# A change to a kernel

A Trainium2 kernel in raw Bass for eight cores. Each change is traced through the code before it is run; then its result is given, and at the end why.

## The inputs

From the reference program:

~~~python
kernel_name = 'mk_dlrm_tower_d1_rec_r8_9a5cf5'
~~~

The reference program's inputs, by name, type and shape, before any split over the cores:

~~~text
dense_ctx: float32 [512, 16]
ids: int32 [512, 48]
tbl_0: float32 [125000, 32]
tbl_1: float32 [1250, 32]
tbl_2: float32 [1000, 32]
tbl_3: float32 [1000, 32]
tbl_4: float32 [125000, 32]
tbl_5: float32 [1250, 32]
tbl_6: float32 [1250, 32]
tbl_7: float32 [1250, 32]
tbl_8: float32 [1250, 32]
tbl_9: float32 [12500, 32]
tbl_10: float32 [1000, 32]
tbl_11: float32 [1250, 32]
tbl_12: float32 [1250, 32]
tbl_13: float32 [1250, 32]
tbl_14: float32 [1000, 32]
tbl_15: float32 [12500, 32]
tbl_16: float32 [12500, 32]
tbl_17: float32 [125000, 32]
tbl_18: float32 [1000, 32]
tbl_19: float32 [12500, 32]
tbl_20: float32 [125000, 32]
tbl_21: float32 [125000, 32]
tbl_22: float32 [12500, 32]
tbl_23: float32 [1250, 32]
tbl_24: float32 [1000, 32]
tbl_25: float32 [1000, 32]
tbl_26: float32 [1000, 32]
tbl_27: float32 [12500, 32]
tbl_28: float32 [1000, 32]
tbl_29: float32 [12500, 32]
tbl_30: float32 [1250, 32]
tbl_31: float32 [125000, 32]
tbl_32: float32 [1250, 32]
tbl_33: float32 [12500, 32]
tbl_34: float32 [1250, 32]
tbl_35: float32 [1000, 32]
tbl_36: float32 [1250, 32]
tbl_37: float32 [12500, 32]
tbl_38: float32 [1250, 32]
tbl_39: float32 [1250, 32]
tbl_40: float32 [1000, 32]
tbl_41: float32 [1000, 32]
tbl_42: float32 [12500, 32]
tbl_43: float32 [1000, 32]
tbl_44: float32 [12500, 32]
tbl_45: float32 [1000, 32]
tbl_46: float32 [1250, 32]
tbl_47: float32 [1000, 32]
W_top1: float32 [208, 512]
b_top1: float32 [512]
W_top2: float32 [512, 256]
b_top2: float32 [256]
W_top3: float32 [256, 1]
L0_rec_W0: float32 [2304, 128]
L0_rec_b0: float32 [128]
L0_rec_W1: float32 [3072, 128]
L0_rec_b1: float32 [128]
~~~

## The kernel

This version passes the check below. Parts that the changes do not touch are left out, as marked.

~~~python
from collections import namedtuple
from contextlib import ExitStack
import numpy as np
import concourse.bass as bass
from concourse import mybir
F32 = mybir.dt.float32
F32R = mybir.dt.float32r
F16 = mybir.dt.float16
I32 = mybir.dt.int32
ALU = mybir.AluOpType
ACT = mybir.ActivationFunctionType
AX_X = mybir.AxisListType.X
CORES = 8
NF, K = 48, 32
BATCH = 512 // CORES
C0, HID = 128, 64
N = 512
TB = N // K
TILES = BATCH // TB
NB = 6
NG = 16
NJ1 = HID // NG
HALF = N // 2
N1, N2, ND = 512, 256, 16
M1, M2 = N1 // 128, N2 // 128
O_ROW = 64
LANES0 = O_ROW + NF
X0_ROWS = [slice(0, O_ROW), slice(O_ROW, LANES0)]
GATHERS0 = TB // 2
QUARTER = HALF // 2
FPG = 128 // TB
GATHERS = NF // FPG
IDS = GATHERS0 + (TILES - 1) * GATHERS
XLO = 64
XROWS = XLO + NF
COVER = [
# ... lines 37 to 54 left out
CH0, CH1 = sum(NI0), NB * NJ1
SEL_A1, SEL_A0, SEL_B = 0, NJ1, NJ1 + 2
NSEL = SEL_B + NB
W_LOTS = [[slice(0, NB), slice(NB, CH0)], [slice(NB * j, NB * (j + 1)) for j in range(NJ1)]]
B_PARTS = [(0, 3), (3, NB)]
WARM_UP = 11
Step = namedtuple("Step", "q layer tile j half D P F")
def make_steps():
    plan = [
        (0, 0, 0, 0, 2, 0, 4), (0, 0, 1, 0, 2, 0, 2), (0, 0, 0, 1, 0, 3, 3), (0, 0, 1, 1, 0, 2, 2),
        (1, 0, 0, 0, 0, 3, 3), (1, 0, 1, 0, 0, 3, 3), (1, 0, 0, 1, 0, 3, 3), (1, 0, 1, 1, 0, 3, 3),
    ]
    layer_1 = [
        [None, None, (1, 3, 2), (1, 3, 2)],
        [(1, 3, 2), (1, 3, 2), (2, 3, 1), (1, 3, 2)],
        [(0, 4, 2), (1, 4, 1), (2, 3, 1), (0, 4, 2)],
        [(0, 4, 2), (1, 4, 1), (2, 3, 1), (2, 2, 2)],
    ]
    layer_0 = [(1, 3, 2), (1, 2, 1)]
    for t, kinds in enumerate(layer_1):
        if t:
            plan += [(1, t, j, None, *kinds[j]) for j in range(2)]
        if t < TILES - 1:
            plan += [(0, t + 1, j, None, *layer_0[j]) for j in range(2)]
        plan += [(1, t, j, None, *kinds[j]) for j in range(2, NJ1)]
    return [Step(q, *p) for q, p in enumerate(plan)]
STEPS = make_steps()
for _s in STEPS:
    assert _s.F >= 1 and _s.D + _s.P + _s.F == (NB if _s.layer else NI0[_s.j])
assert not STEPS[0].P
D_MOST, P_MOST, F_MOST = 2, 4, 2
DEPTH = 3
CP_DEPTH = 2
GATHERS_FIRST = 2
GATHER_AFTER = (3, 5, 7, 7, 9, 10, 11, 12, 13, 15)
assert GATHERS_FIRST + len(GATHER_AFTER) == (TILES - 2) * GATHERS
SPLIT_LOTS = [[slice(lot.start, lot.stop - min(s.F for s in STEPS if (s.layer, s.j) == (layer, j)))
               for j, lot in enumerate(lots)] for layer, lots in enumerate(W_LOTS)]
def find(layer, tile, j, half=None):
    return next(s for s in STEPS if (s.layer, s.tile, s.j) == (layer, tile, j) and s.half in (None, half))
def before(kind, q):
    return sum({"D": s.D, "P": s.P, "F": s.F}[kind] for s in STEPS[:max(q, 0)])
def steps_with(kind, q):
    return sum({"D": s.D, "P": s.P}[kind] > 0 for s in STEPS[:max(q + 1, 0)])
def lots_of(count):
    return [slice(i, min(i + 2, count)) for i in range(0, count, 2)]
def product_lots(s):
    return lots_of(s.P) if s.P == P_MOST else [slice(0, s.P)]
def cols(s):
    return (0, N) if s.half is None else (s.half * HALF, HALF)
def closes(s):
    return s.j == (NJ1 - 1 if s.layer else len(NI0) - 1)
A_DEPTH = 3
RELU_AFTER = NJ1 - 2
MAKE = {s.q: (s.q - A_DEPTH, 0) for s in STEPS}
MAKE[find(0, 0, 1, 1).q] = (0, 2)
MAKE[find(1, 0, 0, 0).q] = (find(0, 0, 0, 1).q, 5)
MAKE[find(0, 1, 0).q] = (find(1, 0, 0, 1).q, 2)
MAKE[find(1, 0, 0, 1).q] = (find(1, 0, 0, 0).q, 5)
for _t in range(2, TILES):
    MAKE[find(0, _t, 0).q] = (find(1, _t - 1, 0).q, 4)
for _t in range(1, TILES):
    MAKE[find(1, _t, 0).q] = (find(1, _t - 1, NJ1 - 2).q, 5)
for _s in STEPS[A_DEPTH + 1:]:
    MAKE[_s.q] = max(MAKE[_s.q], MAKE[_s.q - 1])
SPLIT_X_AFTER = {2: find(1, 0, 2), 3: find(1, 1, 3)}
def pair_lanes():
    rows = np.full((2, CH0, 128), -1)
    done = set()
    for j in range(2):
        for i in range(NI0[j]):
            for big_f in range(len(COVER)):
                for lane, g in enumerate(COVER[big_f][j]):
                    f = NB * big_f + i
                    if (min(f, g), max(f, g)) in done:
                        continue
                    done.add((min(f, g), max(f, g)))
                    rows[0, NB * j + i, NG * big_f + lane] = f * NF + g
                    if f != g:
                        rows[1, NB * j + i, NG * big_f + lane] = g * NF + f
    assert len(done) == NF * (NF + 1) // 2
    return rows
def selections():
    a0 = np.zeros((128, 2, 128), np.float32)
    a1 = np.zeros((128, NJ1, 128), np.float32)
    b = np.zeros((128, NB, 128), np.float32)
    for lane in range(128):
        big_f, big_g = divmod(lane, NG)
        for j in range(2):
            g = COVER[big_f][j][big_g]
            a0[[g, XLO + g], j, lane] = 1
        for j in range(NJ1):
            a1[[NJ1 * big_g + j, HID + NJ1 * big_g + j], j, lane] = 1
        for i in range(NB):
            b[[NB * big_f + i, O_ROW + NB * big_f + i], i, lane] = 1
    return np.concatenate([a1, a0, b], axis=1).reshape(128, -1).astype(np.float16)
def tower_kernel(nc, tables, ids, select, w0_fg, w0_gf, w1, bias, dense_t, wt1, bt1, wt2, bt2, wt3, y):
    with ExitStack() as ctx:
        def sb(name, shape, dt):
            return ctx.enter_context(nc.sbuf_tensor(name, shape, dt))
        def bank(name):
            return ctx.enter_context(nc.psum_tensor(name, [128, N], F32))
        def sem(name):
            return ctx.enter_context(nc.semaphore(name))
        ids_and_bases = sb("ids_and_bases", [128, 2, IDS], I32)
        rows = sb("rows", [128, IDS], I32)
        x0 = sb("x0", [128, HALF], F32)
        gathered = sb("gathered", [128, TILES - 1, GATHERS * K], F32)
        gathered_parts = sb("gathered_parts", [128, TILES - 1, 2, GATHERS * K], F32R)
        x_dram = [nc.dram_tensor(f"x_{t}", (GATHERS, FPG, TB, K), F32, kind="Internal").ap() for t in range(TILES)]
        parts_dram = [nc.dram_tensor(f"x_parts_{t}", (2, GATHERS, FPG, TB, K), F32, kind="Internal").ap()
                      for t in range(TILES)]
        x_stack = sb("x_stack", [128, 2, N], F32R)
        k_stack = sb("k_stack", [128, N], F32R)
        sel = sb("sel", [128, SEL_B, 128], F32R)
        B = sb("B", [128, 2, NB, N], F32)
        c_p = sb("c_p", [128, CP_DEPTH, P_MOST * N], F32)
        c_f = sb("c_f", [128, DEPTH, F_MOST * N], F32)
        hi_p = sb("hi_p", [128, DEPTH, P_MOST * N], F32R)
        lo_p = sb("lo_p", [128, DEPTH, P_MOST * N], F32R)
        hi_d = sb("hi_d", [128, DEPTH, D_MOST * N], F32R)
        lo_d = sb("lo_d", [128, DEPTH, D_MOST * N], F32R)
        w_full = [sb("w0_full", [128, CH0, C0], F32), sb("w1_full", [128, CH1, C0], F32)]
        w_hi = [sb("w0_hi", [128, CH0, C0], F32R), sb("w1_hi", [128, CH1, C0], F32R)]
        w_lo = [sb("w0_lo", [128, CH0, C0], F32R), sb("w1_lo", [128, CH1, C0], F32R)]
        biases = sb("biases", [128, 2 + M1 + M2], F32)
        r0 = sb("r0", [128, N], F32)
        r1 = sb("r1", [128, N], F32)
        s0 = sb("s0", [128, BATCH], F32)
# ... lines 184 to 197 left out
        A = [bank(f"A_{i}") for i in range(A_DEPTH)]
        c_d = [bank("c_d_even"), bank("c_d_odd")]
# ... lines 200 to 204 left out
        def sums_of(s):
            c, n = cols(s)
            if s.layer and s.tile == TILES - 1:
                return [(z[:, 0:HALF], slice(half * HALF, (half + 1) * HALF)) for half, z in enumerate((z1[1], z0))]
            if s.layer:
                return [(z1[s.tile % 2][:, c:c + n], slice(0, n))]
            return [((z1[1] if s.half == 1 else z0)[:, c:c + n], slice(0, n))]
        def part(buffer, s, count, depth=DEPTH):
            n = cols(s)[1]
            return buffer[:, s.q % depth, 0:count * n].rearrange("p (c n) -> p c n", n=n)
# ... lines 215 to 220 left out
        dense_in = sem("dense_in")
# ... lines 222 to 227 left out
        gather_done = [sem(f"gather_done_{t}") for t in range(TILES)]
        x_hi = sem("x_hi")
        x_lo = sem("x_lo")
        x_raw_out = [sem(f"x_raw_out_{t}") for t in range(TILES)]
        x_out = [sem(f"x_out_{t}") for t in range(TILES)]
        x_in = [sem(f"x_in_{t}") for t in range(TILES)]
        B_in = [[sem(f"B_in_{t}_{p}") for p in range(len(B_PARTS))] for t in range(TILES)]
        zeroed = sem("zeroed")
        x0_zeroed = sem("x0_zeroed")
        sel_b0_ready = sem("sel_b0_ready")
# ... lines 238 to 241 left out
        A_ready = sem("A_ready")
        prod_d = sem("prod_d")
        prod_p = sem("prod_p")
        prod_f = sem("prod_f")
# ... lines 246 to 248 left out
        lo_p_ready = sem("lo_p_ready")
# ... lines 250 to 265 left out
        block = ctx.enter_context(nc.Block())
        def relus_before(tile, half=None):
            return (half or 0) if tile == 0 else tile + 1
        def wait_summed(eng, s):
            assert s.P or s.D
            if s.P:
                eng.wait_ge(used_p, steps_with("P", s.q))
            else:
                eng.wait_ge(used_d, steps_with("D", s.q))
        def wait_f_free(eng, s):
            if s.q >= DEPTH:
                eng.wait_ge(used_f, s.q - DEPTH + 1)
        def wait_d_free(eng, s):
            if steps_with("D", s.q - DEPTH):
                eng.wait_ge(used_d, steps_with("D", s.q - DEPTH))
        def wait_p_free(eng, s):
            if steps_with("P", s.q - DEPTH):
                eng.wait_ge(used_p, steps_with("P", s.q - DEPTH))
        @block.sync
        def _(sp):
            sp.dma_start(ids_and_bases[:], ids.rearrange("p (h i) -> p h i", h=2)).then_inc(ids_in, 16)
            sp.dma_start(sel_raw, select.rearrange("p (s l) -> p s l", s=NSEL)).then_inc(sel_in, 16)
            for j, lot in enumerate(W_LOTS[0]):
                sp.dma_start(w_full[0][:, lot, :], w0_fg[:, lot, :]).then_inc(w0_in[j], 16)
                sp.dma_start(gf_raw[:, lot, :], w0_gf[:, lot, :]).then_inc(w0_in[j], 16)
            sp.dma_start(biases[:, 0:2], bias).then_inc(bias_in, 16)
            for j, lot in enumerate(W_LOTS[1]):
                if j in (1, 2):
                    sp.wait_ge(x0_in[j - 1], 16 * (GATHERS0 // 2))
                sp.dma_start(w_full[1][:, lot, :], w1[:, lot, :]).then_inc(w1_in[j], 16)
            def send_x(t):
                sp.wait_ge(gather_done[t], 16 * GATHERS)
                sp.dma_start(x_dram[t].rearrange("j f b k -> (f b) j k"),
                             gathered[:, t - 1, :].rearrange("p (j k) -> p j k", k=K)).then_inc(x_raw_out[t], 16)
            def send_parts(t):
                sp.wait_ge(x_lo, t)
                sp.dma_start(parts_dram[t].rearrange("h j f b k -> (f b) (h j) k"),
                             gathered_parts[:, t - 1, :, :].rearrange("p h (j k) -> p (h j) k", k=K)
                             .bitcast(F32)).then_inc(x_out[t], 16)
            def load_stack(t):
                if t >= 3:
                    sp.wait_ge(A_ready, find(0, t - 2, 1).q + 1)
                sp.wait_ge(zeroed, 1)
                sp.wait_ge(x_out[t], 16)
                for h, row in enumerate((0, XLO)):
                    sp.dma_start(x_stack[row:row + NF, t % 2, :].bitcast(F32),
                                 parts_dram[t][h].rearrange("j f b k -> (j f) (b k)")).then_inc(x_in[t], 16)
            def load_B(t, p):
                lo, hi = B_PARTS[p]
                sp.wait_ge(x_raw_out[t], 16)
                if t >= 2:
                    sp.wait_ge(prod_f, find(1, t - 2, NJ1 - 1).q + 1)
                sp.dma_start(B[:, t % 2, lo:hi, :], x_dram[t].rearrange("j f b k -> (j f) (b k)")
                             .rearrange("(F o i) n -> F o i n", i=NB, o=1)[:, :, lo:hi, :]
                             .to_broadcast([NF // NB, NG, hi - lo, N])).then_inc(B_in[t][p], 16)
            def place(t):
                send_x(t)
                send_parts(t)
                load_B(t, 0)
                load_stack(t)
                load_B(t, 1)
            place(1)
            sp.dma_start(s0[0:ND, :], dense_t).then_inc(dense_in, 16)
            sp.dma_start(biases[:, 2:2 + M1], bt1).then_inc(mlp_in, 16)
            sp.dma_start(biases[:, 2 + M1:2 + M1 + M2], bt2).then_inc(mlp_in, 16)
            sp.dma_start(wt2_sb[:], wt2.rearrange("(c p) n -> p c n", p=128)).then_inc(mlp_in, 16)
            sp.dma_start(wt3_sb[:], wt3).then_inc(mlp_in, 16)
            for t in range(2, TILES):
                place(t)
            sp.wait_ge(used_f, find(0, TILES - 1, 1).q + 1)
            sp.dma_start(wt1_sb, wt1.rearrange("(c p) n -> p c n", p=128)).then_inc(mlp_in, 16)
            sp.wait_ge(y_ready, 1)
            sp.dma_start(y, y_sb[:]).then_inc(y_out, 16)
            sp.wait_ge(y_out, 16)
        @block.gpsimd
        def _(pool):
            pool.memset(x0_parts[0:O_ROW, :, :, QUARTER:].bitcast(F32), 0.0).then_inc(x0_zeroed, 1)
            pool.wait_ge(x0_zeroed, 1)
            pool.memset(x0_parts[O_ROW:, :, :, 0:QUARTER].bitcast(F32), 0.0).then_inc(x0_zeroed, 1)
            pool.wait_ge(x0_zeroed, 2)
            pool.wait_ge(ids_in, 16)
            pool.tensor_tensor(rows[:], ids_and_bases[:, 0, :], ids_and_bases[:, 1, :], ALU.add).then_inc(rows_ready, 1)
            pool.wait_ge(rows_ready, 1)
            for g in range(GATHERS0):
                pool.indirect_dma_start(x0[0:LANES0, g * K:(g + 1) * K], None, tables,
                                        bass.IndirectOffsetOnAxis(rows[0:LANES0, g:g + 1], 0)
                                        ).then_inc(x0_in[g // (GATHERS0 // 2)], 16)
            def gather(t, j):
                at = GATHERS0 + (t - 1) * GATHERS + j
                pool.indirect_dma_start(gathered[:, t - 1, j * K:(j + 1) * K], None, tables,
                                        bass.IndirectOffsetOnAxis(rows[:, at:at + 1], 0)
                                        ).then_inc(gather_done[t], 16)
            def lo_parts(s):
                wait_p_free(pool, s)
                for lot in lots_of(s.P):
                    pool.wait_ge(hi_p_ready, before("P", s.q) + lot.stop)
                    pool.tensor_tensor(part(lo_p, s, s.P)[:, lot, :], part(c_p, s, s.P, CP_DEPTH)[:, lot, :],
                                       part(hi_p, s, s.P)[:, lot, :].bitcast(F32),
                                       ALU.subtract).then_inc(lo_p_ready, lot.stop - lot.start)
            for j in range(GATHERS):
                gather(1, j)
            later = [(t, j) for t in range(2, TILES) for j in range(GATHERS)]
# ... lines 368 to 375 left out
        def _(act):
            act.wait_ge(sel_in, 16)
            act.activation(sel[:], sel_raw[:, 0:SEL_B], ACT.Copy).then_inc(sel_ready, 1)
            def hi_weights(layer, j):
                lot = SPLIT_LOTS[layer][j]
                if layer:
                    act.wait_ge(w1_in[j], 16)
                else:
                    act.wait_ge(w0_summed, j + 1)
                act.activation(w_hi[layer][:, lot, :], w_full[layer][:, lot, :],
                               ACT.Copy).then_inc(w_hi_ready[layer], 1)
            def x0_hi_part(half):
                act.wait_ge(x0_in[half], 16 * (GATHERS0 // 2))
                for e, rows_of in enumerate(X0_ROWS):
                    act.activation(x0_parts[rows_of, half, 0, e * QUARTER:(e + 1) * QUARTER],
                                   x0[rows_of, half * QUARTER:(half + 1) * QUARTER], ACT.Copy).then_inc(x0_hi, 1)
            def copy_b0(half):
                for pair in range(NB // 2):
                    n = half * (NB // 2) + pair
                    act.wait_ge(b0_psum, n + 1)
                    act.activation(B[:, 0, 2 * pair:2 * pair + 2, half * HALF:(half + 1) * HALF],
                                   b_banks[n % 3][:].rearrange("p (i n) -> p i n", i=2), ACT.Copy).then_inc(b0_ready, 1)
            def split_x(t):
                act.wait_ge(gather_done[t], 16 * GATHERS)
                act.activation(gathered_parts[:, t - 1, 0, :], gathered[:, t - 1, :], ACT.Copy).then_inc(x_hi, 1)
            def hi_parts_d(s):
                n = cols(s)[1]
                if s.D:
                    wait_d_free(act, s)
                for d in range(s.D):
                    g = before("D", s.q) + d
                    act.wait_ge(prod_d, g + 1)
                    act.activation(part(hi_d, s, s.D)[:, d, :], c_d[g % 2][:, 0:n], ACT.Copy).then_inc(hi_d_ready, 1)
            def hi_parts_p(s):
                if s.q == DEPTH:
                    act.wait_ge(A_ready, find(0, 0, 1, 1).q + 1)
                wait_p_free(act, s)
                for lot in lots_of(s.P):
                    made = next(made for made in product_lots(s) if made.stop >= lot.stop)
                    act.wait_ge(prod_p, before("P", s.q) + made.stop)
                    act.activation(part(hi_p, s, s.P)[:, lot, :], part(c_p, s, s.P, CP_DEPTH)[:, lot, :],
                                   ACT.Copy).then_inc(hi_p_ready, lot.stop - lot.start)
            def relu_0(t, half=None):
                last = find(0, t, len(NI0) - 1, half)
                c, n = cols(last)
                wait_summed(act, last)
                if t:
                    act.wait_ge(A_ready, find(1, t - 1, NJ1 - 1).q + 1)
                    act.wait_ge(sum0, t)
                    act.wait_ge(k_lo, relus_before(t))
                z = sums_of(last)[0][0]
                act.activation(k_stack[0:HID, c:c + n], z[0:HID], ACT.Relu, bias=biases[0:HID, 0:1])
                act.activation(r0[:, c:c + n], z, ACT.Relu, bias=biases[:, 0:1]).then_inc(relu0, 1)
            def relu_1(t, half=None):
                if half == 0:
                    act.wait_ge(half_summed, 1)
                else:
                    wait_summed(act, find(1, t, NJ1 - 1))
                if t:
                    act.wait_ge(sum1, t)
                sums, at = sums_of(find(1, t, NJ1 - 1))[half or 0]
                act.activation(r1[:, at], sums, ACT.Relu, bias=biases[:, 1:2]).then_inc(relu1, 1)
            hi_weights(0, 0)
            hi_weights(0, 1)
# ... lines 440 to 444 left out
            def after(s):
                if s == find(0, 0, 0, 0):
                    hi_weights(1, 1)
                    copy_b0(1)
                if s == find(0, 0, 1, 0):
                    hi_weights(1, 2)
                if s == find(0, 0, 0, 1):
                    relu_0(0, 0)
                if s == find(0, 0, 1, 1):
                    split_x(1)
                    hi_weights(1, 3)
                if s == find(1, 0, 0, 0):
                    relu_0(0, 1)
                if s.layer and s.j == 1 and s.tile:
                    relu_1(s.tile - 1)
            for s in STEPS:
                hi_parts_d(s)
                if s.P:
                    hi_parts_p(s)
                for t in SPLIT_X_AFTER:
                    if s == SPLIT_X_AFTER[t]:
                        split_x(t)
                if s.layer and s.j == RELU_AFTER and s.tile < TILES - 1:
                    relu_0(s.tile + 1)
                after(s)
            relu_1(TILES - 1, 0)
            relu_1(TILES - 1, 1)
            act.wait_ge(mlp_in, 16 * 5)
            for m in range(0, M1, 2):
                act.wait_ge(h1_psum, m + 1)
                act.activation(h1[:, m, :], h1_banks[m][:, 0:BATCH], ACT.Relu,
                               bias=biases[:, 2 + m:3 + m]).then_inc(h1_ready[0], 1)
            act.wait_ge(h2_psum, 1)
            act.activation(h2[:, 0, :], h2_banks[0][:, 0:BATCH], ACT.Relu,
                           bias=biases[:, 2 + M1:3 + M1]).then_inc(h2_ready[0], 1)
            act.wait_ge(y_psum, 1)
            act.activation(y_sb[:], y_bank[0:1, 0:BATCH], ACT.Copy).then_inc(y_ready, 1)
        @block.vector
        def _(dve):
            dve.memset(x_stack[32:64].bitcast(F32), 0.0).then_inc(zeroed, 1)
            dve.memset(s0[0:HID, :], 0.0).then_inc(zeroed, 1)
            def sum_w0(j):
                lot = W_LOTS[0][j]
                dve.wait_ge(w0_in[j], 16 * 2)
                dve.tensor_tensor(w_full[0][:, lot, :], w_full[0][:, lot, :], gf_raw[:, lot, :],
                                  ALU.add).then_inc(w0_summed, 1)
            def lo_weights(layer, j):
                lot = SPLIT_LOTS[layer][j]
                if not layer:
                    dve.wait_ge(w0_summed, j + 1)
                dve.wait_ge(w_hi_ready[layer], j + 1)
                dve.tensor_tensor(w_lo[layer][:, lot, :], w_full[layer][:, lot, :], w_hi[layer][:, lot, :].bitcast(F32),
                                  ALU.subtract).then_inc(w_lo_ready[layer], 1)
            def x0_lo_part(half):
                for e, rows_of in enumerate(X0_ROWS):
                    dve.wait_ge(x0_hi, 2 * half + e + 1)
                    here = slice(e * QUARTER, (e + 1) * QUARTER)
                    dve.tensor_tensor(x0_parts[rows_of, half, 1, here],
                                      x0[rows_of, half * QUARTER:(half + 1) * QUARTER],
                                      x0_parts[rows_of, half, 0, here].bitcast(F32), ALU.subtract).then_inc(x0_lo, 1)
            def split_x(t):
                dve.wait_ge(x_hi, t)
                dve.tensor_tensor(gathered_parts[:, t - 1, 1, :], gathered[:, t - 1, :],
                                  gathered_parts[:, t - 1, 0, :].bitcast(F32), ALU.subtract).then_inc(x_lo, 1)
            def wait_B(s, upto):
                if s.tile == 0:
                    dve.wait_ge(b0_ready, (s.half or 0) * (NB // 2) + (upto + 1) // 2 if s.layer == 0 else NB)
                    return
                for p, (lo, hi) in enumerate(B_PARTS):
                    if upto > lo:
                        dve.wait_ge(B_in[s.tile][p], 16)
            def products(s):
                c, n = cols(s)
                dve.wait_ge(A_ready, s.q + 1)
                a = A[s.q % A_DEPTH][:, 0:n]
                wide = a.rearrange("p (o n) -> p o n", o=1)
                for d in range(s.D):
                    g = before("D", s.q) + d
                    wait_B(s, s.P + d + 1)
                    if g >= 2:
                        dve.wait_ge(lo_d_ready, g - 1)
                    dve.tensor_tensor(c_d[g % 2][:, 0:n], B[:, s.tile % 2, s.P + d, c:c + n], a,
                                      ALU.mult).then_inc(prod_d, 1)
                if s.P:
                    wait_B(s, s.P)
                    if before("P", s.q - CP_DEPTH + 1):
                        dve.wait_ge(lo_p_ready, before("P", s.q - CP_DEPTH + 1))
                    for lot in product_lots(s):
                        count = lot.stop - lot.start
                        dve.tensor_tensor(part(c_p, s, s.P, CP_DEPTH)[:, lot, :], B[:, s.tile % 2, lot, c:c + n],
                                          wide.to_broadcast([128, count, n]), ALU.mult).then_inc(prod_p, count)
                if s.layer and s.j == RELU_AFTER + 1 and s.tile < TILES - 1:
                    split_k(s.tile + 1)
                wait_B(s, s.D + s.P + s.F)
                wait_f_free(dve, s)
                dve.tensor_tensor(part(c_f, s, s.F), B[:, s.tile % 2, s.D + s.P:s.D + s.P + s.F, c:c + n],
                                  wide.to_broadcast([128, s.F, n]), ALU.mult).then_inc(prod_f, 1)
            def lo_parts_d(s):
                n = cols(s)[1]
                if s.D:
                    wait_d_free(dve, s)
                for d in range(s.D):
                    g = before("D", s.q) + d
                    dve.wait_ge(hi_d_ready, g + 1)
                    dve.tensor_tensor(part(lo_d, s, s.D)[:, d, :], c_d[g % 2][:, 0:n],
                                      part(hi_d, s, s.D)[:, d, :].bitcast(F32), ALU.subtract).then_inc(lo_d_ready, 1)
            def split_k(t, half=None):
                c, n = cols(find(0, t, len(NI0) - 1, half))
                dve.wait_ge(relu0, relus_before(t, half) + 1)
                dve.tensor_tensor(k_stack[HID:, c:c + n], r0[0:HID, c:c + n], k_stack[0:HID, c:c + n].bitcast(F32),
                                  ALU.subtract).then_inc(k_lo, 1)
            def sum_0(t):
                dve.wait_ge(relu0, relus_before(t + 1))
                dve.tensor_reduce(s0[HID:, t * TB:(t + 1) * TB], r0[HID:, :].rearrange("p (b k) -> p b k", k=K),
                                  AX_X, ALU.add).then_inc(sum0, 1)
            def sum_1(t, half=None):
                first, n = (0, N) if half is None else (half * HALF, HALF)
                dve.wait_ge(relu1, t + (half or 0) + 1)
                dve.tensor_reduce(s1[:, t * TB + first // K:t * TB + (first + n) // K],
                                  r1[:, first:first + n].rearrange("p (b k) -> p b k", k=K),
                                  AX_X, ALU.add).then_inc(sum1, 1)
# ... lines 566 to 573 left out
            def after(s):
                if s == find(0, 0, 1, 1):
                    split_k(0, 0)
                    lo_weights(1, 2)
                    split_x(1)
                if s == find(1, 0, 1, 0):
                    split_k(0, 1)
                    lo_weights(1, 3)
                if s == find(1, 0, 1, 1):
                    sum_0(0)
                for t in SPLIT_X_AFTER:
                    if s == SPLIT_X_AFTER[t]:
                        split_x(t)
                if s.layer and s.j == 2 and s.tile:
                    sum_1(s.tile - 1)
                if s.layer and s.j == 0 and s.tile:
                    sum_0(s.tile)
# ... lines 591 to 609 left out
        def _(pe):
            def from_x0(out, which, half):
                matrix = sel[0:LANES0, which, :] if which < SEL_B else sel_b0[0:LANES0, which - SEL_B, :]
                for h in range(2):
                    last = pe.matmul(out, matrix, x0_parts[0:LANES0, half, h, :], start=h == 0, stop=h == 1)
                return last
            def make_A(s):
                if s.q >= A_DEPTH:
                    pe.wait_ge(prod_f, s.q - A_DEPTH + 1)
                out = A[s.q % A_DEPTH]
                c, n = cols(s)
                if s.layer:
                    pe.wait_ge(k_lo, relus_before(s.tile, s.half if s.tile == 0 and s.half is not None else 1) + 1)
                    pe.matmul(out[:, 0:n], sel[:, SEL_A1 + s.j, :], k_stack[:, c:c + n],
                              start=True, stop=True).then_inc(A_ready, 1)
                elif s.tile == 0:
                    pe.wait_ge(x0_lo, 2 * s.half + 2)
                    from_x0(out[:, 0:n], SEL_A0 + s.j, s.half).then_inc(A_ready, 1)
                else:
                    pe.wait_ge(x_in[s.tile], 2 * 16)
                    pe.matmul(out[:], sel[0:XROWS, SEL_A0 + s.j, :], x_stack[0:XROWS, s.tile % 2, :],
                              start=True, stop=True).then_inc(A_ready, 1)
            def make_b0(half, pairs):
                pe.wait_ge(x0_lo, 2 * half + 2)
                for pair in pairs:
                    n = half * (NB // 2) + pair
                    if n >= 3:
                        pe.wait_ge(b0_ready, n - 2)
                    for i in range(2):
                        last = from_x0(b_banks[n % 3][:, i * HALF:(i + 1) * HALF], SEL_B + 2 * pair + i, half)
                    last.then_inc(b0_psum, 1)
            def chunks(s, between):
# ... lines 642 to 644 left out
                def add(sums, weight, products, start=False, stop=False):
                    for z, at in sums:
                        last = pe.matmul(z, weight, products[:, at], start=start, stop=stop)
                    return last
                for sums in rounds:
                    used_up = sums is rounds[-1]
                    pe.wait_ge(prod_f, s.q + 1)
                    for f in range(s.F):
                        last = add(sums, w_of[:, NB * s.j + s.D + s.P + f, :], part(c_f, s, s.F)[:, f, :],
# ... lines 654 to 674 left out
            def h1_of_s0(m):
                pe.matmul(h1_banks[m][:, 0:BATCH], wt1_sb[:, 0, m * 128:(m + 1) * 128], s0[:], start=True, stop=False)
            def start_mlp():
                pe.wait_ge(sum0, TILES)
                pe.wait_ge(zeroed, 2)
                pe.wait_ge(dense_in, 16)
                pe.wait_ge(mlp_in, 16 * 5)
                pe.wait_ge(relu0, relus_before(TILES))
                pe.wait_ge(relu1, TILES - 1)
                pe.wait_ge(prod_f, len(STEPS) - 1)
                for m in range(M1 - 1):
                    h1_of_s0(m)
# ... lines 687 to 696 left out
            for s in STEPS:
                if s.layer == 0 and s.j == 0:
                    if s.tile:
                        pe.wait_ge(relu0, relus_before(s.tile))
                    elif s.half:
                        pe.wait_ge(b0_ready, NB)
                if s.layer and s.j == 0 and s.half != 1:
                    if s.tile == 0:
                        pe.wait_ge(b0_ready, NB)
                    if s.tile == 1:
                        pe.wait_ge(relu0, 2)
# ... lines 708 to 712 left out
                def between():
                    if (s.q, done[0]) == (0, 1):
                        make_b0(1, range(NB // 2))
                    if (s.q, done[0]) == (0, 2):
                        pe.wait_ge(b0_ready, NB // 2 + 1)
                        make_A(STEPS[2])
                    for target in STEPS:
                        if target.q >= A_DEPTH and MAKE[target.q] == (s.q, done[0]):
                            make_A(target)
                    done[0] += 1
# ... lines 723 to 728 left out
            for m in range(M1):
                pe.matmul(h1_banks[m][:, 0:BATCH], wt1_sb[:, 1, m * 128:(m + 1) * 128], s1[:], start=False,
                          stop=True).then_inc(h1_psum, 1)
            pe.wait_ge(lo_d_ready, before("D", len(STEPS)))
            pe.wait_ge(prod_f, len(STEPS))
            for c in range(M1):
                pe.wait_ge(h1_ready[c % 2], c // 2 + 1)
# ... lines 736 to 744 left out
def kernel(**inputs):
# ... lines 746 to 750 left out
    def by_lane(a):
        quarters = a[:TB].reshape(2, 2, GATHERS0 // 2, NF).transpose(1, 3, 0, 2).reshape(2, NF, GATHERS0)
        fill = O_ROW - NF
        first = np.concatenate([quarters[0], quarters[0, :fill], quarters[1], quarters[1, :fill]])
        rest = a[TB:].reshape(TILES - 1, TB, GATHERS, FPG).transpose(3, 1, 0, 2).reshape(128, -1)
        return np.concatenate([first, rest], axis=1)
    fg, gf = pair_lanes()
    w0 = np.asarray(inputs["L0_rec_W0"])
    w0 = np.concatenate([w0, np.zeros((1, C0), w0.dtype)])
    w1 = np.asarray(inputs["L0_rec_W1"]).reshape(128 // NG, NB, NG, NJ1, C0)
    wt1 = np.asarray(inputs["W_top1"])
    nz = HID + C0
    arrays = {
        "tables": np.concatenate(tables),
        "select": selections(),
        "w0_fg": w0[fg.T],
        "w0_gf": w0[gf.T],
        "w1": w1.transpose(0, 2, 3, 1, 4).reshape(128, CH1, C0),
        "bias": np.stack([np.asarray(inputs["L0_rec_b0"]), np.asarray(inputs["L0_rec_b1"])], axis=1),
        "wt1": np.concatenate([wt1[nz:], np.zeros((HID - ND, N1), wt1.dtype), wt1[:HID], wt1[HID:nz]]),
        "bt1": np.asarray(inputs["b_top1"]).reshape(M1, 128).T,
        "wt2": np.asarray(inputs["W_top2"]),
        "bt2": np.asarray(inputs["b_top2"]).reshape(M2, 128).T,
# ... lines 774 to 779 left out
    for core in range(CORES):
# ... lines 781 to 785 left out
    for name, a in {**arrays, **per_core[0]}.items():
        args[name] = nc.dram_tensor(name, a.shape, mybir.dt.from_np(a.dtype), kind="ExternalInput").ap()
    args["y"] = nc.dram_tensor("y", (BATCH, 1), F32, kind="ExternalOutput").ap().rearrange("b o -> o b")
# ... lines 789 to 792 left out
~~~

## The check

Each version is built for the chip and then run in the instruction-level simulator with its race detector on. The run must end, and the outputs must be finite and agree with the reference within bounds. A version can fail by a data race, a semaphore race, a deadlock, NaN or inf, wrong values, a read of memory that it has not written, or a refusal by the build. The simulator fills memory that was never written with NaN and refuses most reads of bytes that still belong to an earlier tile.

## Change 1, to the kernel above

~~~diff
--- before.py
+++ after.py
@@ -20,6 +20,7 @@
 NB = 6
 NG = 16
 NJ1 = HID // NG
+NFB = NF // NB
 HALF = N // 2
 N1, N2, ND = 512, 256, 16
 M1, M2 = N1 // 128, N2 // 128
@@ -71,12 +72,12 @@
         [(0, 4, 2), (1, 4, 1), (2, 3, 1), (2, 2, 2)],
     ]
     layer_0 = [(1, 3, 2), (1, 2, 1)]
-    for t, kinds in enumerate(layer_1):
-        if t:
-            plan += [(1, t, j, None, *kinds[j]) for j in range(2)]
+    plan += [(0, 1, j, None, *layer_0[j]) for j in range(2)]
+    plan += [(1, 0, j, None, *layer_1[0][j]) for j in range(2, NJ1)]
+    for t in range(1, TILES):
         if t < TILES - 1:
             plan += [(0, t + 1, j, None, *layer_0[j]) for j in range(2)]
-        plan += [(1, t, j, None, *kinds[j]) for j in range(2, NJ1)]
+        plan += [(1, t, j, None, *layer_1[t][j]) for j in range(NJ1)]
     return [Step(q, *p) for q, p in enumerate(plan)]
 STEPS = make_steps()
 for _s in STEPS:
@@ -84,9 +85,9 @@
 assert not STEPS[0].P
 D_MOST, P_MOST, F_MOST = 2, 4, 2
 DEPTH = 3
-CP_DEPTH = 2
+B_SLOTS = 3
 GATHERS_FIRST = 2
-GATHER_AFTER = (3, 5, 7, 7, 9, 10, 11, 12, 13, 15)
+GATHER_AFTER = (2, 3, 4, 5, 8, 9, 10, 11, 12, 13)
 assert GATHERS_FIRST + len(GATHER_AFTER) == (TILES - 2) * GATHERS
 SPLIT_LOTS = [[slice(lot.start, lot.stop - min(s.F for s in STEPS if (s.layer, s.j) == (layer, j)))
                for j, lot in enumerate(lots)] for layer, lots in enumerate(W_LOTS)]
@@ -105,19 +106,16 @@
 def closes(s):
     return s.j == (NJ1 - 1 if s.layer else len(NI0) - 1)
 A_DEPTH = 3
-RELU_AFTER = NJ1 - 2
 MAKE = {s.q: (s.q - A_DEPTH, 0) for s in STEPS}
 MAKE[find(0, 0, 1, 1).q] = (0, 2)
 MAKE[find(1, 0, 0, 0).q] = (find(0, 0, 0, 1).q, 5)
+MAKE[find(1, 0, 0, 1).q] = (find(1, 0, 0, 0).q, 5)
 MAKE[find(0, 1, 0).q] = (find(1, 0, 0, 1).q, 2)
-MAKE[find(1, 0, 0, 1).q] = (find(1, 0, 0, 0).q, 5)
-for _t in range(2, TILES):
-    MAKE[find(0, _t, 0).q] = (find(1, _t - 1, 0).q, 4)
-for _t in range(1, TILES):
-    MAKE[find(1, _t, 0).q] = (find(1, _t - 1, NJ1 - 2).q, 5)
 for _s in STEPS[A_DEPTH + 1:]:
     MAKE[_s.q] = max(MAKE[_s.q], MAKE[_s.q - 1])
-SPLIT_X_AFTER = {2: find(1, 0, 2), 3: find(1, 1, 3)}
+RELU_0_AFTER = {t: find(0, t, 1).q + 2 for t in range(1, TILES)}
+SPLIT_K_IN = {t: find(0, t, 1).q + 3 for t in range(1, TILES)}
+SPLIT_X_AFTER = {t: (find(1, 0, 1, 0) if t == 1 else STEPS[find(0, t, 0).q - 4]) for t in range(1, TILES)}
 def pair_lanes():
     rows = np.full((2, CH0, 128), -1)
     done = set()
@@ -129,9 +127,9 @@
                     if (min(f, g), max(f, g)) in done:
                         continue
                     done.add((min(f, g), max(f, g)))
-                    rows[0, NB * j + i, NG * big_f + lane] = f * NF + g
+                    rows[0, NB * j + i, NFB * lane + big_f] = f * NF + g
                     if f != g:
-                        rows[1, NB * j + i, NG * big_f + lane] = g * NF + f
+                        rows[1, NB * j + i, NFB * lane + big_f] = g * NF + f
     assert len(done) == NF * (NF + 1) // 2
     return rows
 def selections():
@@ -139,7 +137,7 @@
     a1 = np.zeros((128, NJ1, 128), np.float32)
     b = np.zeros((128, NB, 128), np.float32)
     for lane in range(128):
-        big_f, big_g = divmod(lane, NG)
+        big_g, big_f = divmod(lane, NFB)
         for j in range(2):
             g = COVER[big_f][j][big_g]
             a0[[g, XLO + g], j, lane] = 1
@@ -160,18 +158,17 @@
         rows = sb("rows", [128, IDS], I32)
         x0 = sb("x0", [128, HALF], F32)
         gathered = sb("gathered", [128, TILES - 1, GATHERS * K], F32)
-        gathered_parts = sb("gathered_parts", [128, TILES - 1, 2, GATHERS * K], F32R)
+        x_raw = sb("x_raw", [NF, N], F32)
         x_dram = [nc.dram_tensor(f"x_{t}", (GATHERS, FPG, TB, K), F32, kind="Internal").ap() for t in range(TILES)]
-        parts_dram = [nc.dram_tensor(f"x_parts_{t}", (2, GATHERS, FPG, TB, K), F32, kind="Internal").ap()
-                      for t in range(TILES)]
         x_stack = sb("x_stack", [128, 2, N], F32R)
-        k_stack = sb("k_stack", [128, N], F32R)
+        k_stack = sb("k_stack", [128, 2, N], F32R)
         sel = sb("sel", [128, SEL_B, 128], F32R)
-        B = sb("B", [128, 2, NB, N], F32)
-        c_p = sb("c_p", [128, CP_DEPTH, P_MOST * N], F32)
+        B = sb("B", [128, B_SLOTS, NB, N], F32)
+        at = (nc.sbuf_base + 31) // 32 * 32
+        c_p = sb("c_p", [128, DEPTH, P_MOST * N], F32)
+        lo_p = nc.alloc_sbuf_tensor_at("lo_p", [128, DEPTH, P_MOST * N], F32R, offset=at)
         c_f = sb("c_f", [128, DEPTH, F_MOST * N], F32)
         hi_p = sb("hi_p", [128, DEPTH, P_MOST * N], F32R)
-        lo_p = sb("lo_p", [128, DEPTH, P_MOST * N], F32R)
         hi_d = sb("hi_d", [128, DEPTH, D_MOST * N], F32R)
         lo_d = sb("lo_d", [128, DEPTH, D_MOST * N], F32R)
         w_full = [sb("w0_full", [128, CH0, C0], F32), sb("w1_full", [128, CH1, C0], F32)]
@@ -229,7 +226,6 @@
         x_hi = sem("x_hi")
         x_lo = sem("x_lo")
         x_raw_out = [sem(f"x_raw_out_{t}") for t in range(TILES)]
-        x_out = [sem(f"x_out_{t}") for t in range(TILES)]
         x_in = [sem(f"x_in_{t}") for t in range(TILES)]
         B_in = [[sem(f"B_in_{t}_{p}") for p in range(len(B_PARTS))] for t in range(TILES)]
         zeroed = sem("zeroed")
@@ -297,34 +293,25 @@
                 sp.wait_ge(gather_done[t], 16 * GATHERS)
                 sp.dma_start(x_dram[t].rearrange("j f b k -> (f b) j k"),
                              gathered[:, t - 1, :].rearrange("p (j k) -> p j k", k=K)).then_inc(x_raw_out[t], 16)
-            def send_parts(t):
-                sp.wait_ge(x_lo, t)
-                sp.dma_start(parts_dram[t].rearrange("h j f b k -> (f b) (h j) k"),
-                             gathered_parts[:, t - 1, :, :].rearrange("p h (j k) -> p (h j) k", k=K)
-                             .bitcast(F32)).then_inc(x_out[t], 16)
-            def load_stack(t):
-                if t >= 3:
-                    sp.wait_ge(A_ready, find(0, t - 2, 1).q + 1)
-                sp.wait_ge(zeroed, 1)
-                sp.wait_ge(x_out[t], 16)
-                for h, row in enumerate((0, XLO)):
-                    sp.dma_start(x_stack[row:row + NF, t % 2, :].bitcast(F32),
-                                 parts_dram[t][h].rearrange("j f b k -> (j f) (b k)")).then_inc(x_in[t], 16)
+            def load_raw(t):
+                sp.wait_ge(x_raw_out[t], 16)
+                if t >= 2:
+                    sp.wait_ge(x_lo, t - 1)
+                sp.dma_start(x_raw[:], x_dram[t].rearrange("j f b k -> (j f) (b k)")).then_inc(x_in[t], 16)
             def load_B(t, p):
                 lo, hi = B_PARTS[p]
-                sp.wait_ge(x_raw_out[t], 16)
-                if t >= 2:
-                    sp.wait_ge(prod_f, find(1, t - 2, NJ1 - 1).q + 1)
-                sp.dma_start(B[:, t % 2, lo:hi, :], x_dram[t].rearrange("j f b k -> (j f) (b k)")
-                             .rearrange("(F o i) n -> F o i n", i=NB, o=1)[:, :, lo:hi, :]
-                             .to_broadcast([NF // NB, NG, hi - lo, N])).then_inc(B_in[t][p], 16)
+                if t >= B_SLOTS:
+                    sp.wait_ge(prod_f, find(1, t - B_SLOTS, NJ1 - 1).q + 1)
+                sp.dma_start(B[:, t % B_SLOTS, lo:hi, :], x_dram[t].rearrange("j f b k -> (j f) (b k)")
+                             .rearrange("(o F i) n -> o F i n", i=NB, o=1)[:, :, lo:hi, :]
+                             .to_broadcast([NG, NFB, hi - lo, N])).then_inc(B_in[t][p], 16)
             def place(t):
                 send_x(t)
-                send_parts(t)
+                load_raw(t)
                 load_B(t, 0)
-                load_stack(t)
                 load_B(t, 1)
             place(1)
+            sp.wait_ge(zeroed, 2)
             sp.dma_start(s0[0:ND, :], dense_t).then_inc(dense_in, 16)
             sp.dma_start(biases[:, 2:2 + M1], bt1).then_inc(mlp_in, 16)
             sp.dma_start(biases[:, 2 + M1:2 + M1 + M2], bt2).then_inc(mlp_in, 16)
@@ -356,10 +343,9 @@
                                         bass.IndirectOffsetOnAxis(rows[:, at:at + 1], 0)
                                         ).then_inc(gather_done[t], 16)
             def lo_parts(s):
-                wait_p_free(pool, s)
                 for lot in lots_of(s.P):
                     pool.wait_ge(hi_p_ready, before("P", s.q) + lot.stop)
-                    pool.tensor_tensor(part(lo_p, s, s.P)[:, lot, :], part(c_p, s, s.P, CP_DEPTH)[:, lot, :],
+                    pool.tensor_tensor(part(lo_p, s, s.P)[:, lot, :], part(c_p, s, s.P)[:, lot, :],
                                        part(hi_p, s, s.P)[:, lot, :].bitcast(F32),
                                        ALU.subtract).then_inc(lo_p_ready, lot.stop - lot.start)
             for j in range(GATHERS):
@@ -396,8 +382,11 @@
                     act.activation(B[:, 0, 2 * pair:2 * pair + 2, half * HALF:(half + 1) * HALF],
                                    b_banks[n % 3][:].rearrange("p (i n) -> p i n", i=2), ACT.Copy).then_inc(b0_ready, 1)
             def split_x(t):
-                act.wait_ge(gather_done[t], 16 * GATHERS)
-                act.activation(gathered_parts[:, t - 1, 0, :], gathered[:, t - 1, :], ACT.Copy).then_inc(x_hi, 1)
+                act.wait_ge(x_in[t], 16)
+                act.wait_ge(zeroed, 1)
+                if t >= 3:
+                    act.wait_ge(A_ready, find(0, t - 2, 1).q + 1)
+                act.activation(x_stack[0:NF, t % 2, :], x_raw[:], ACT.Copy).then_inc(x_hi, 1)
             def hi_parts_d(s):
                 n = cols(s)[1]
                 if s.D:
@@ -413,18 +402,19 @@
                 for lot in lots_of(s.P):
                     made = next(made for made in product_lots(s) if made.stop >= lot.stop)
                     act.wait_ge(prod_p, before("P", s.q) + made.stop)
-                    act.activation(part(hi_p, s, s.P)[:, lot, :], part(c_p, s, s.P, CP_DEPTH)[:, lot, :],
+                    act.activation(part(hi_p, s, s.P)[:, lot, :], part(c_p, s, s.P)[:, lot, :],
                                    ACT.Copy).then_inc(hi_p_ready, lot.stop - lot.start)
             def relu_0(t, half=None):
                 last = find(0, t, len(NI0) - 1, half)
                 c, n = cols(last)
                 wait_summed(act, last)
+                if t >= 2:
+                    act.wait_ge(A_ready, find(1, t - 2, NJ1 - 1).q + 1)
                 if t:
-                    act.wait_ge(A_ready, find(1, t - 1, NJ1 - 1).q + 1)
                     act.wait_ge(sum0, t)
                     act.wait_ge(k_lo, relus_before(t))
                 z = sums_of(last)[0][0]
-                act.activation(k_stack[0:HID, c:c + n], z[0:HID], ACT.Relu, bias=biases[0:HID, 0:1])
+                act.activation(k_stack[0:HID, t % 2, c:c + n], z[0:HID], ACT.Relu, bias=biases[0:HID, 0:1])
                 act.activation(r0[:, c:c + n], z, ACT.Relu, bias=biases[:, 0:1]).then_inc(relu0, 1)
             def relu_1(t, half=None):
                 if half == 0:
@@ -451,7 +441,6 @@
                 if s == find(0, 0, 0, 1):
                     relu_0(0, 0)
                 if s == find(0, 0, 1, 1):
-                    split_x(1)
                     hi_weights(1, 3)
                 if s == find(1, 0, 0, 0):
                     relu_0(0, 1)
@@ -464,8 +453,9 @@
                 for t in SPLIT_X_AFTER:
                     if s == SPLIT_X_AFTER[t]:
                         split_x(t)
-                if s.layer and s.j == RELU_AFTER and s.tile < TILES - 1:
-                    relu_0(s.tile + 1)
+                for t in RELU_0_AFTER:
+                    if s.q == RELU_0_AFTER[t]:
+                        relu_0(t)
                 after(s)
             relu_1(TILES - 1, 0)
             relu_1(TILES - 1, 1)
@@ -504,8 +494,8 @@
                                       x0_parts[rows_of, half, 0, here].bitcast(F32), ALU.subtract).then_inc(x0_lo, 1)
             def split_x(t):
                 dve.wait_ge(x_hi, t)
-                dve.tensor_tensor(gathered_parts[:, t - 1, 1, :], gathered[:, t - 1, :],
-                                  gathered_parts[:, t - 1, 0, :].bitcast(F32), ALU.subtract).then_inc(x_lo, 1)
+                dve.tensor_tensor(x_stack[XLO:XROWS, t % 2, :], x_raw[:],
+                                  x_stack[0:NF, t % 2, :].bitcast(F32), ALU.subtract).then_inc(x_lo, 1)
             def wait_B(s, upto):
                 if s.tile == 0:
                     dve.wait_ge(b0_ready, (s.half or 0) * (NB // 2) + (upto + 1) // 2 if s.layer == 0 else NB)
@@ -523,21 +513,21 @@
                     wait_B(s, s.P + d + 1)
                     if g >= 2:
                         dve.wait_ge(lo_d_ready, g - 1)
-                    dve.tensor_tensor(c_d[g % 2][:, 0:n], B[:, s.tile % 2, s.P + d, c:c + n], a,
+                    dve.tensor_tensor(c_d[g % 2][:, 0:n], B[:, s.tile % B_SLOTS, s.P + d, c:c + n], a,
                                       ALU.mult).then_inc(prod_d, 1)
                 if s.P:
                     wait_B(s, s.P)
-                    if before("P", s.q - CP_DEPTH + 1):
-                        dve.wait_ge(lo_p_ready, before("P", s.q - CP_DEPTH + 1))
+                    wait_p_free(dve, s)
                     for lot in product_lots(s):
                         count = lot.stop - lot.start
-                        dve.tensor_tensor(part(c_p, s, s.P, CP_DEPTH)[:, lot, :], B[:, s.tile % 2, lot, c:c + n],
+                        dve.tensor_tensor(part(c_p, s, s.P)[:, lot, :], B[:, s.tile % B_SLOTS, lot, c:c + n],
                                           wide.to_broadcast([128, count, n]), ALU.mult).then_inc(prod_p, count)
-                if s.layer and s.j == RELU_AFTER + 1 and s.tile < TILES - 1:
-                    split_k(s.tile + 1)
+                for t in SPLIT_K_IN:
+                    if s.q == SPLIT_K_IN[t]:
+                        split_k(t)
                 wait_B(s, s.D + s.P + s.F)
                 wait_f_free(dve, s)
-                dve.tensor_tensor(part(c_f, s, s.F), B[:, s.tile % 2, s.D + s.P:s.D + s.P + s.F, c:c + n],
+                dve.tensor_tensor(part(c_f, s, s.F), B[:, s.tile % B_SLOTS, s.D + s.P:s.D + s.P + s.F, c:c + n],
                                   wide.to_broadcast([128, s.F, n]), ALU.mult).then_inc(prod_f, 1)
             def lo_parts_d(s):
                 n = cols(s)[1]
@@ -551,7 +541,8 @@
             def split_k(t, half=None):
                 c, n = cols(find(0, t, len(NI0) - 1, half))
                 dve.wait_ge(relu0, relus_before(t, half) + 1)
-                dve.tensor_tensor(k_stack[HID:, c:c + n], r0[0:HID, c:c + n], k_stack[0:HID, c:c + n].bitcast(F32),
+                dve.tensor_tensor(k_stack[HID:, t % 2, c:c + n], r0[0:HID, c:c + n],
+                                  k_stack[0:HID, t % 2, c:c + n].bitcast(F32),
                                   ALU.subtract).then_inc(k_lo, 1)
             def sum_0(t):
                 dve.wait_ge(relu0, relus_before(t + 1))
@@ -575,7 +566,6 @@
                 if s == find(0, 0, 1, 1):
                     split_k(0, 0)
                     lo_weights(1, 2)
-                    split_x(1)
                 if s == find(1, 0, 1, 0):
                     split_k(0, 1)
                     lo_weights(1, 3)
@@ -620,13 +610,13 @@
                 c, n = cols(s)
                 if s.layer:
                     pe.wait_ge(k_lo, relus_before(s.tile, s.half if s.tile == 0 and s.half is not None else 1) + 1)
-                    pe.matmul(out[:, 0:n], sel[:, SEL_A1 + s.j, :], k_stack[:, c:c + n],
+                    pe.matmul(out[:, 0:n], sel[:, SEL_A1 + s.j, :], k_stack[:, s.tile % 2, c:c + n],
                               start=True, stop=True).then_inc(A_ready, 1)
                 elif s.tile == 0:
                     pe.wait_ge(x0_lo, 2 * s.half + 2)
                     from_x0(out[:, 0:n], SEL_A0 + s.j, s.half).then_inc(A_ready, 1)
                 else:
-                    pe.wait_ge(x_in[s.tile], 2 * 16)
+                    pe.wait_ge(x_lo, s.tile)
                     pe.matmul(out[:], sel[0:XROWS, SEL_A0 + s.j, :], x_stack[0:XROWS, s.tile % 2, :],
                               start=True, stop=True).then_inc(A_ready, 1)
             def make_b0(half, pairs):
@@ -757,7 +747,7 @@
     fg, gf = pair_lanes()
     w0 = np.asarray(inputs["L0_rec_W0"])
     w0 = np.concatenate([w0, np.zeros((1, C0), w0.dtype)])
-    w1 = np.asarray(inputs["L0_rec_W1"]).reshape(128 // NG, NB, NG, NJ1, C0)
+    w1 = np.asarray(inputs["L0_rec_W1"]).reshape(NFB, NB, NG, NJ1, C0)
     wt1 = np.asarray(inputs["W_top1"])
     nz = HID + C0
     arrays = {
@@ -765,7 +755,7 @@
         "select": selections(),
         "w0_fg": w0[fg.T],
         "w0_gf": w0[gf.T],
-        "w1": w1.transpose(0, 2, 3, 1, 4).reshape(128, CH1, C0),
+        "w1": w1.transpose(2, 0, 3, 1, 4).reshape(128, CH1, C0),
         "bias": np.stack([np.asarray(inputs["L0_rec_b0"]), np.asarray(inputs["L0_rec_b1"])], axis=1),
         "wt1": np.concatenate([wt1[nz:], np.zeros((HID - ND, N1), wt1.dtype), wt1[:HID], wt1[HID:nz]]),
         "bt1": np.asarray(inputs["b_top1"]).reshape(M1, 128).T,
~~~

### Trace

1. Hunks in order.
 - `NFB` = 8. Plan reordered. `CP_DEPTH` dropped, `B_SLOTS` = 3, new `GATHER_AFTER`.
 - `MAKE` trimmed; `RELU_0_AFTER`, `SPLIT_K_IN`, `SPLIT_X_AFTER` by step number.
 - Lane order becomes 8·big_g + big_f in `pair_lanes`, `selections`, `load_B`, `w1`.
 - `gathered_parts`, `parts_dram`, `x_out` go; `x_raw` comes; `k_stack` gets two slots, `B` three; `c_p` gets three and `lo_p` lies on it.
 - SP: `load_raw`, `load_B`, `sp.wait_ge(zeroed, 2)`. Pool: `lo_parts` loses its wait.
 - ACT and DVE: `split_x`, `relu_0`, `split_k`, `products`. PE: `make_A` waits `x_lo`.

2. Step numbers. TB=16, TILES=4, GATHERS=6. q0-7 are unchanged; q8,9 = layer 0 tile 1; q10,11 = layer 1 tile 0 j=2,3; q12,13 = layer 0 tile 2; q14-17 = layer 1 tile 1; q18,19 = layer 0 tile 3; q20-23 and q24-27 = layer 1 tiles 2 and 3. There are 28 steps. `RELU_0_AFTER` = 11, 15, 21; `SPLIT_K_IN` = 12, 16, 22; `SPLIT_X_AFTER` = q5, q8, q14. `GATHER_AFTER` has 10 entries, so 2+10 = 12 meets the assertion.

3. Lanes. Do weights and data agree? `B` is filled from "(o F i) n -> o F i n" broadcast to [16, 8, 3, 512], so lane = 8·o+F holds feature 6F+i. `divmod(lane, NFB)` gives the same big_f, as do `NFB * lane + big_f` in the pair rows and `transpose(2, 0, 3, 1, 4)`, whose axes become (NG, NFB, NJ1, NB, C0). All four agree. The repeated dimension is on the DMA source, and the Trainium skill's DMA page allows a source to repeat.

4. Space. Per partition: -4608 (`gathered_parts`), +2048 (`x_raw`), +2048 (`k_stack`), +12288 (`B`), +8192 (`c_p`), -24576 (`lo_p`) = -4608 bytes. It shrinks, provided `at` is where `c_p` lands; `at` rounds `nc.sbuf_base` up to 32 just before `c_p`. How the builder places `c_p` is not printed.

5. `c_p` under `lo_p`. Who overwrites whom? DVE writes slot q%3 after `wait_p_free(dve, s)`. At q=5, `used_p` ≥ steps_with(P, 2) = 1; at q=12, `used_p` ≥ steps_with(P, 9) = 8. ACT reads `c_p` into `hi_p`, then Pool waits `hi_p_ready` for that same lot and writes the same elements in place. Lots of 2 match on both engines, so Pool never writes a lot ACT has yet to read. PE's lo matmuls need `lo_p_ready`; the increments of `used_p` lie in `chunks`, partly left out. Pool's removed wait is covered by ACT's `wait_p_free` before `hi_p_ready`. At q=3 slot 0 is first written after DVE's `A_ready` ≥ 4, so even a view of `x0_parts` there would have its four A products made. Where the views lie is left out.

6. Does the new DVE wait close a cycle? DVE at q waits for PE's P part of q-3. Anything PE waits for inside step q-3 must come from DVE before q. A(6) and A(7) in step 4 need `k_lo` 2, from DVE after q5; DVE first waits on step 4 at q6. A(8) in step 6 needs `x_lo` 1, after q5. A(12) in step 9 needs `x_lo` 2, after q8. A(14) in step 11 needs `k_lo` 3, inside products of q12, which wait only on step 9. A(18) in step 15 needs `x_lo` 3, after q14. A(24) in step 21 needs `k_lo` 5, inside q22, which waits on step 19. No cycle.

7. `MAKE` order. (2,5),(2,5),(4,5),(4,5),(6,2),(6,2),(7,0)... is monotone, so `A_ready` counts in step order. A(9) at (6,2) needs `prod_f` 7, from q6 itself, which needs only earlier A values.

8. `x_raw` and `x_stack`. `load_raw(t)` follows `x_raw_out[t]` and, for t ≥ 2, `x_lo` ≥ t-1, which covers both readers since DVE waited on ACT's `x_hi`. One DMA gives `x_in` 16, matching `act.wait_ge(x_in[t], 16)`. ACT writes rows 0-47 after `zeroed` ≥ 1, DVE rows 64-111, and rows 48-63 remain zero. Slot reuse at t=3 waits `A_ready` ≥ 10, beyond A(9). DVE's two SBUF inputs both start at partition 0, so the quadrant hazard of the Trainium skill's VectorE page is absent. PE's `x_lo` wait covers all 112 rows.

9. Does `split_x` starve? Tile 2's gathers end after Pool step 5, and tile 3's after step 13. ACT reaches `split_x(2)` after its hi parts of q8 and `split_x(3)` after q14, so Pool has what it needs. SP's `load_raw(3)` needs `x_lo` 2, from DVE after q8; `load_B(3)` needs `prod_f` 12 and comes after `load_raw(3)`. The Pool gather loop is partly left out.

10. `B`. Tiles 1 and 2 use untouched slots 1 and 2; tile 3 reuses slot 0 after q11, the last tile 0 step. `load_B` lost its own `x_raw_out` wait, but `load_raw` makes SP wait for that semaphore first. Closed.

11. `k_stack` and `r0`. `relu_0(2)` waits `A_ready` ≥ 12 (q11's A, last reader of slot 0), `sum0` ≥ 2 (DVE after q14) and `k_lo` ≥ 3. `relu_0(3)` waits `A_ready` ≥ 18, `sum0` ≥ 3 (after q20), `k_lo` ≥ 4. For t=1, slot 1 is new and the `sum0` and `k_lo` waits guard `r0`. The dropped wait on tile t-1's last A guarded the single slot only.

12. PSUM. `z0` is reused at q12 after `relu0` ≥ 3, made by ACT at step 11; at q18 after 4, made at step 15. Could ACT at step 11 need PE step 12? `relu_0(1)` needs only the sums of q9. Tile 3's layer 1 sums go to `z1[1]` and `z0`; its A(24) needs `k_lo` 5, which follows `relu_0(3)`. The `z1` waits are partly left out; `relu_1(0)` at step 15 and `relu_1(1)` at step 21 precede their reuse steps 20 and 24.

13. `s0`. The removed stack path previously put SP behind DVE; now `sp.wait_ge(zeroed, 2)` orders the dense DMA after the second memset directly. `wt1` waits `used_f` ≥ 20, from q19, the last layer 0 step.

14. No fault is found. The riskiest access is DVE's write of `c_p` over `lo_p`, closed by `wait_p_free(dve, s)`, with the placement by `at` as the remaining doubt. The forecast is that the version passes.

Verdict before the run: it passes the check (chance of passing: 82 in 100).

### Result

The version passed the check.

## Why change 1 passed

A near version failed with a data race:

~~~text
RaceCondition: Single-core race (core 0)
WRITE(s0) without proper synchronization with prior op WRITE(s0) which is DVE instruction #2, but this WRITE is only synchronized with DVE instructions through #0. The current op is SDMA packets on HWDGE queue of SP (qSPDynamicHW) engines 0,1,2,3,4,5,6,7,8,9,10,11,12,13,14,15 (#15 on engine 0).
Prior Instruction I-558 : DVE Memset out=[dt.float32@s0_set:[[64, 64], [1, 64]]] mode=Const constant=0  update:S[zeroed]++1
[cut]
~~~

From that version to this one:

~~~diff
--- before.py
+++ after.py
@@ -312,4 +312,5 @@
                 load_B(t, 1)
             place(1)
+            sp.wait_ge(zeroed, 2)
             sp.dma_start(s0[0:ND, :], dense_t).then_inc(dense_in, 16)
             sp.dma_start(biases[:, 2:2 + M1], bt1).then_inc(mlp_in, 16)
~~~

The weak place was `s0`. DVE zeroes `s0[0:HID, :]` (64 partitions, 64 columns) as its second memset, and SP's dense DMA writes `s0[0:ND, :]`, the first 16 of those partitions. The writes overlap, so something must order them.

In the kernel before the change, `send_parts(1)` held SP at `sp.wait_ge(x_lo, 1)` for t = 1, an increment made by DVE's `split_x(1)` long after both memsets. The change removes that path, along with `load_stack`'s `sp.wait_ge(zeroed, 1)`. The new `load_raw(1)` waits only for `x_raw_out[1]`, since its `x_lo` wait begins at t = 2, and `load_B(1, p)` adds none. SP's other earlier waits, `x0_in` and `gather_done`, count Pool's gather DMAs. So without the new line no DVE instruction is ordered before the dense DMA, which fits the message's "only synchronized with DVE instructions through #0".

The near version lacks `sp.wait_ge(zeroed, 2)`, and the message names this pair: a DVE Memset on `s0_set` with 64 partitions, against a WRITE(s0) on SP's queue. With the line, SP needs both memsets' increments. The count 2 matters, as `zeroed` at 1 shows only the `x_stack` memset.

The rule, from the message: a DMA's write must be synchronized with an engine's earlier write to the same bytes. That a late memset would wipe the dense features is not run.

On a chip. No chip run of this version is shown, and a pass in the simulator leaves that open.

The trace in hindsight. The forecast was right. Step 13 decided it: the removed path had held SP behind DVE, and `sp.wait_ge(zeroed, 2)` orders the dense DMA after the second memset. Step 14 instead ranks DVE's write of `c_p` over `lo_p` as the riskiest access; the near run shows only the `s0` line at work.

The recount agrees: -4608 bytes, `RELU_0_AFTER` 11, 15, 21, and `used_f` 20.

Steps 5, 9 and 12 rest partly on left-out lines (`chunks`, Pool's gather loop, the views), and step 4 on the placement by `at`. The pass settles these doubts for the simulator only.

To carry over. When a change removes a block of DMAs and its waits, list every later instruction on that queue that relied on those waits. Here the dense load into `s0` got a direct wait for the second DVE memset, with its count of 2.
